# A change to a kernel

A Trainium2 kernel in raw Bass. Each change is traced through the code before it is run; then its result is given, and at the end why.

## The inputs

From the reference program:

~~~python
kernel_name = 'mk_decoder_preln_d1_seqx_r4_d495e4'
~~~

The reference program's inputs, by name, type and shape:

~~~text
x: float32 [2, 1024, 256]
ctx_1024: float32 [2, 154, 256]
fside_Bx16xSxS2_0: float32 [2, 16, 1024, 154]
mask_Bx16xSxS2_bk1: bool [2, 16, 1024, 154]
L0_attn_w_qkv: float32 [256, 768]
L0_attn_w_out: float32 [512, 256]
L0_attn_alpha: float32 [16]
L0_attn_beta: float32 [16]
L0_xattn_Wq: float32 [256, 1024]
L0_xattn_bq: float32 [1024]
L0_xattn_Wk: float32 [256, 1024]
L0_xattn_bk: float32 [1024]
L0_xattn_Wv: float32 [256, 1024]
L0_xattn_bv: float32 [1024]
L0_xattn_Wo: float32 [1024, 256]
L0_xattn_bo: float32 [256]
L0_ffn_gate_w: float32 [8, 256]
L0_ffn_gate_b: float32 [8]
L0_ffn_w1: float32 [8, 256, 352]
L0_ffn_b1: float32 [8, 352]
L0_ffn_w3: float32 [8, 256, 352]
L0_ffn_b3: float32 [8, 352]
L0_ffn_w2: float32 [8, 352, 256]
L0_ffn_b2: float32 [8, 256]
L0_ffn_sw1: float32 [256, 352]
L0_ffn_sb1: float32 [352]
L0_ffn_sw3: float32 [256, 352]
L0_ffn_sb3: float32 [352]
L0_ffn_sw2: float32 [352, 256]
L0_ffn_sb2: float32 [256]
~~~

## The kernel

This version passes the check below. Parts that the changes do not touch are left out, as marked.

~~~python
from collections import namedtuple
from contextlib import ExitStack
import numpy as np
import concourse.bass as bass
from concourse import mybir
ALU = mybir.AluOpType
ACT = mybir.ActivationFunctionType
AX = mybir.AxisListType
F32 = mybir.dt.float32
U8 = mybir.dt.uint8
I32 = mybir.dt.int32
U32 = mybir.dt.uint32
P = 128
B = 2
S = 1024
D = 256
N = B * S
NT = N // P
NCH = 4
# ... lines 20 to 24 left out
NE = 8
F = 352
MT = [(0, 128), (128, 128), (256, 96)]
# ... lines 28 to 36 stand in the diff
NA = 10
ADDS = []
for _s in range(NS):
    if _s not in MIXED:
        ADDS.append((_s, 0))
    elif MIXED.index(_s) % 2:
# ... lines 43 to 50 stand in the diff
    def __init__(self, sem, events):
        self.sem = sem
        self.at = {event: n + 1 for n, event in enumerate(events)}
        self.count = 0
    def __getitem__(self, event):
        return self.at[event]
    def next(self, event):
        self.count += 1
        assert self.at[event] == self.count, (event, self.count)
        return self.sem, 1
class Steps:
    def __init__(self, sem):
        self.sem = sem
        self.count = 0
    def next(self):
        self.count += 1
        return self.sem, 1
# ... lines 68 to 71 left out
    def wait_ge(self, sem, n):
        if n > self.past.get(id(sem), 0):
            self.engine.wait_ge(sem, n)
            self.past[id(sem)] = n
Use = namedtuple("Use", "i e empty filled drained")
class Banks:
# ... lines 78 to 83 left out
    def fill(self, key, i, back):
        e, empty = self.given[i]
# ... lines 86 to 89 left out
    def take(self, key, drains=1):
        i = self.turn % 8
        self.turn += 1
        self.drains[i] += drains
        return self.fill(key, i, i)
# ... lines 95 to 108 left out
TRIOS = [(0, 3), (3, 6), (6, 8)]
ORDER = [2 * j + r for lo, hi in TRIOS for r in range(2) for j in range(lo, hi)]
CROSSED = [ORDER[i ^ (i // 4 % 2)] for i in range(H)]
PHI = [("k", 0), ("k", 1), ("q", 0), ("q", 1)]
PHK = [("k", 0), ("k", 1)]
# ... lines 114 to 122 stand in the diff
    return v.rearrange("(a n) -> a n", a=1).broadcast_to([P, n])
def per_token(v):
    return v.rearrange("p (t a) -> p t a", a=1).broadcast_to([P, 4, NE])
def per_expert(v):
    return v.rearrange("p (a n) -> p a n", a=1).broadcast_to([P, 4, NE])
def by_slot(v, n):
    return v.rearrange("p (s a) -> p s a", a=1).broadcast_to([P, n, NE])
def by_end(v, n):
    return v.rearrange("p (a n) -> p a n", a=1).broadcast_to([P, n, NE])
def decoder(nc, A, xs, out):
    with ExitStack() as ctx:
        def sb(name, shape, dt=F32):
            return ctx.enter_context(nc.sbuf_tensor(name, shape, dt))
        def sem(name):
            return ctx.enter_context(nc.semaphore(name))
        def signal(name, events):
            return Signal(sem(name), events)
        pb = ctx.enter_context(nc.psum_tensor("pb", [P, 8, 512], F32))
        full = [sem(f"full{i}") for i in range(8)]
        free = [sem(f"free{i}") for i in range(8)]
        bank = Banks()
        x = sb("x", [P, NT, D])
        ident = sb("ident", [P, P])
# ... lines 146 to 163 left out
        mx = sb("mx", [P, 4, 4, H])
        gw = sb("gw", [P, 2, 32])
# ... lines 166 to 172 stand in the diff
        tokid = sb("tokid", [P, NT, 4], I32)
        b13 = sb("b13", [P, 2, 3])
        sw1 = sb("sw1", [P, 2, F])
        sw3 = sb("sw3", [P, 2, F])
        sw2 = sb("sw2", [P, 3, D])
        hA0 = sb("hA0", [P, 256])
        hZ = sb("hZ", [P, 3, 256])
        lg = sb("lg", [P, 4, NE])
        ga = sb("ga", [P, 4, NE])
# ... lines 182 to 189 left out
        nti = sb("nti", [P, NE], I32)
        ntf = sb("ntf", [P, NE])
# ... lines 192 to 203 stand in the diff
        vm = [KV[:, a:a + 1024].rearrange("p (h n) -> p h n", h=H) for a in (2464, 3744)]
        vr = [KV[:, a:a + 256].rearrange("p (g n) -> p g n", g=4) for a in (3488, 4768)]
        eb = KV[:, 0:NE * 704]
        ebM = KV[:, NE * 704:(NE + 2) * 704].rearrange("p (g n) -> p g n", g=2)
# ... lines 208 to 215 left out
        ew2 = R3[:, 0:NE * 768]
        wout = sb("wout", [P, 4, D])
# ... lines 218 to 220 left out
        R2 = sb("R2", [P, 7168])
# ... lines 222 to 226 left out
        xsl = R2[:, 0:NR * D].rearrange("p (s r n) -> p s r n", s=NR, r=4)
        xsw = R2[:, 2048:2048 + 4 * NS].rearrange("p (s n) -> p s n", s=NS)
        xsT = R2[:, 2192:2704].rearrange("p (s k r b) -> p s k r b", s=2, r=4, k=2)
        sA = R2[:, 2704:3408].rearrange("p (s n) -> p s n", s=2)
# ... lines 231 to 240 stand in the diff
        kvb = R1[:, 2048:3072].rearrange("p (k n) -> p k n", k=2)
        runs = [R1[:, a:a + 4096].rearrange("p (w j n) -> p w j n", w=2, j=4) for a in (3072, 8192)]
# ... lines 243 to 246 left out
        att = [R1[:, a:a + 2464].rearrange("p (h k) -> p h k", h=H) for a in (4576, 2048, 7040)]
        wts = [KV[:, 5024:7584], R1[:, 9504:12064]]
# ... lines 249 to 263 stand in the diff
        in_cst = sem("in_cst")
        in_bv = sem("in_bv")
        in_x = [sem(f"in_x{c}") for c in range(NCH)]
# ... lines 267 to 273 left out
        in_sm = sem("in_sm")
        in_fs = [sem(f"in_fs{s}") for s in range(2)]
        in_mk = [sem(f"in_mk{s}") for s in range(2)]
        in_ew = sem("in_ew")
        in_ew2 = sem("in_ew2")
# ... lines 279 to 284 stand in the diff
        base_out3 = sem("base_out3")
# ... lines 286 to 313 left out
        gatexp = signal("gatexp", range(NCH))
        gated = signal("gated", range(NCH))
        placed = signal("placed", range(NCH))
# ... lines 317 to 323 stand in the diff
        copied = signal("copied", range(NX))
# ... lines 325 to 330 stand in the diff
        def spent(kc):
# ... lines 332 to 335 left out
        def _(e):
            w = Waits(e)
            def turned(k, c):
                for h in range(2):
# ... lines 340 to 344 left out
                    w.wait_ge(free[u.e], u.empty)
# ... lines 346 to 408 left out
            def divided(c):
                quarters = [bank.take(("div", c, t)) for t in range(4)]
# ... lines 411 to 492 left out
            def product(u8, hf):
# ... lines 494 to 499 left out
                for n in range(8):
                    u, to = uses[n // 2], 64 * (n % 2 ^ n // 4)
                    w.wait_ge(free[u.e], u.empty)
                    e.matmul(pb[to:to + 64, u.i, 0:256], vm[b][:, 8 * hf + n, :], turned_in(n), start=True, stop=False)
                for g in range(2):
                    for r in (0, 2, 1, 3):
                        u, to = uses[2 * g + r // 2], 64 * (r % 2 ^ g)
# ... lines 507 to 645 left out
            place(3)
# ... lines 647 to 656 stand in the diff
                for q in range(2):
                    u = bank.take(("hid", s, q))
                    w.wait_ge(free[u.e], u.empty)
                    for k in range(2):
                        ins = e.matmul(pb[:, u.i, 0:F], xsT[:, s % 2, k, :, :].rearrange("p r b -> p (r b)"),
                                       ew13[:, bass.ds(w_reg[s] * 1408 + q * 704 + k * F, F)],
# ... lines 663 to 678 stand in the diff
                w.wait_ge(hsilu.sem, hsilu[s])
                w.wait_ge(free[u.e], u.empty)
# ... lines 681 to 683 left out
            def results(s):
# ... lines 685 to 687 left out
                w.wait_ge(in_ew2, 272)
                w.wait_ge(unit.sem, unit[0])
                w.wait_ge(free[u.e], u.empty)
                for m, mw in enumerate(HT):
                    ins = e.matmul(pb[:, u.i, 0:D], sT[0:mw, s % 2, m, :],
# ... lines 693 to 708 stand in the diff
                if s == 0:
# ... lines 710 to 722 left out
                if s - 2 in MIXED:
# ... lines 724 to 729 stand in the diff
            def turned(k, c):
# ... lines 731 to 735 left out
                for h in range(2):
                    u = bank["xnT", k, c, h]
                    w.wait_ge(full[u.i], u.filled)
                    e.copy(xnT[:, r, h, :], pb[:, u.i, :]).then_inc(free[u.i], 1)
            def normalise(k, c):
                n = NORMS.index((k, c))
                if n >= 2:
                    d = bank[("xnT", *NORMS[n - 2], 1)]
                    w.wait_ge(full[d.i], d.filled)
                    w.wait_ge(to_xs, 128 * sum(kc[0] == 3 for kc in NORMS[:n - 1]))
# ... lines 746 to 916 left out
            def silu(s):
                w.wait_ge(hmul.sem, hmul[s])
                e.activation(sZ[:, s % 2, :], sZ[:, s % 2, :], ACT.Silu).then_inc(*hsilu.next(s))
            def hidden_turned(s):
# ... lines 921 to 923 left out
                    w.wait_ge(full[d.i], d.filled)
# ... lines 925 to 955 stand in the diff
                    v = e.value_load(prow[0:1, ex:ex + 1], min_val=ex * RG, max_val=ex * RG + N)
                    e.dma_start(xs[bass.ds(v, P), :], A["pad"][ex * P:(ex + 1) * P, :]).then_inc(pad_xs, 16)
# ... lines 958 to 975 stand in the diff
                    shared_silu(3, 1)
                if s < NS:
# ... lines 978 to 980 left out
                if s == 0:
# ... lines 982 to 996 stand in the diff
            w = Waits(e)
            def stats(k, c, lo=0, hi=4):
# ... lines 999 to 1040 left out
                e.tensor_scalar(dec2[:, :, :], dec2[:, :, :], 1.0, None, ALU.add).then_inc(*decay.next("add"))
                w.wait_ge(decay.sem, decay["add"])
# ... lines 1043 to 1124 left out
            def scores(t, groups=range(3)):
# ... lines 1126 to 1133 left out
                for g in groups:
                    lo, hi = TRIOS[g]
# ... lines 1136 to 1187 left out
            def step(op, *args, **kw):
                w.wait_ge(chain.sem, chain.count)
                op(*args, **kw).then_inc(*chain.next())
# ... lines 1191 to 1194 left out
            def gate(c, amid=None):
# ... lines 1196 to 1227 left out
                w.wait_ge(chain.sem, chain.count)
                e.tensor_tensor(gt[:, :, :], o1[:, 4 * c:4 * c + 4, :], o2[:, 4 * c:4 * c + 4, :], ALU.add
                                ).then_inc(*gated.next(c))
            def place(c):
# ... lines 1232 to 1237 left out
                         ALU.add)
                p4 = pb[:, u.i, 0:32].rearrange("p (t n) -> p t n", t=4)
# ... lines 1240 to 1246 stand in the diff
                w.wait_ge(chain.sem, chain.count)
                e.tensor_copy(pos[:, c, :, :], posf[:, :, :]).then_inc(*placed.next(c))
# ... lines 1249 to 1321 left out
            for u8 in range(1, NU):
# ... lines 1323 to 1369 left out
                if u8 in (2, 4, 6):
                    stats(3, u8 // 2 - 1, 0, 2)
                if u8 < 7:
                    attended(u8 - 1)
            def rows_turned(s):
# ... lines 1375 to 1380 stand in the diff
            stats(3, 3, 0, 2)
# ... lines 1382 to 1384 left out
            n_e = cnt[:, 4, :]
# ... lines 1386 to 1407 left out
            w.wait_ge(chain.sem, chain.count)
            e.tensor_copy(sei[:, :, 0:NA], seA).then_inc(*slots.next("early"))
            shared_out(2, 1)
            logits(3)
            gate(3, lambda: shared_act(3, 0))
# ... lines 1413 to 1429 stand in the diff
                step(e.tensor_tensor_scan, end[:, :], ones[:, 0:NE], ntf[:, :], 0.0, ALU.mult, ALU.add)
                step(e.tensor_scalar, end[:, :], end[:, :], float(NF - NA), None, ALU.min)
# ... lines 1432 to 1437 left out
            def late_slots():
# ... lines 1439 to 1445 left out
                step(e.tensor_tensor, ntf2[:, 0:m], se[:, 0, 1:m + 1], se[:, 0, 0:m], ALU.is_gt)
                step(e.scalar_tensor_tensor, out=need[:, NA + 1:NF], in0=ntf2[:, 0:m], scalar=16.0,
# ... lines 1448 to 1474 stand in the diff
                f = FULL.index(s)
                w.wait_ge(slots.sem, slots["early" if f < NA else "late"])
                b_reg[s] = e.value_load(sei[0:1, 0, f:f + 1], min_val=0, max_val=NE - 1)
            def hidden(s):
# ... lines 1479 to 1491 left out
                w.wait_ge(free[v.i], v.drained)
# ... lines 1493 to 1499 stand in the diff
                    u = bank["hid", s, q]
# ... lines 1501 to 1506 left out
                e.tensor_tensor(sZ[:, i2, :], sZ[:, i2, :], sA[:, i2, :], ALU.mult).then_inc(*hmul.next(s))
            def results(s):
                u = bank["y", s]
# ... lines 1510 to 1522 stand in the diff
            for s in range(NS + 2):
                if s + 1 < NS:
# ... lines 1525 to 1536 left out
                    late_jumps()
# ... lines 1538 to 1546 stand in the diff
        def _(e):
# ... lines 1548 to 1586 left out
            def scatter_rows(c, k, i):
                e.indirect_dma_start(
                    out=xs, out_offset=bass.IndirectOffsetOnAxis(ap=pos[:, c, k, i:i + 1].bitcast(U32), axis=0),
                    in_=xn[:, NORMS.index((3, c)) % 2, i, :], in_offset=None).then_inc(to_xs, 16)
            def second_weights(c):
                w.wait_ge(to_xs, 128 * c + 64)
                w.wait_ge(in_sm, 224)
                b2 = NORMS.index((3, c)) % 2
                e.tensor_copy(xn[:, b2, :, D + 1:D + 3].bitcast(I32), tokid[:, 4 * c:4 * c + 4, 2:4])
                e.tensor_copy(xn[:, b2, :, D + 3], wsel[:, 1, :]).then_inc(*second.next(c))
                w.wait_ge(second.sem, second[c])
            def scatter(c, between=None):
                w.wait_ge(placed.sem, placed[c])
                w.wait_ge(to_xs, 128 * c)
                for i in range(4):
                    scatter_rows(c, 0, i)
                if between is not None:
# ... lines 1604 to 1607 left out
            def add_sb2(c):
                w.wait_ge(in_sm, 224)
# ... lines 1610 to 1659 left out
            w.wait_ge(to_xs, 128 * 2)
# ... lines 1661 to 1669 left out
            w.wait_ge(to_xs, 128 * 3)
# ... lines 1671 to 1673 left out
            w.wait_ge(base_out, 80)
# ... lines 1675 to 1680 stand in the diff
                if follows:
                    f = FULL.index(s)
                    w.wait_ge(slots.sem, slots["early" if f < NA else "late"])
# ... lines 1684 to 1692 left out
                if k or FULL.index(s) >= NA:
                    w.wait_ge(base_out3, 16)
# ... lines 1695 to 1704 stand in the diff
            xv = A["x"].rearrange("b (t p) d -> p (b t) d", p=P)
# ... lines 1706 to 1728 left out
            e.dma_start(wout[:, :, :], A["L0_attn_w_out"].rearrange("(k p) n -> p k n", p=P)).then_inc(in_wout, 16)
# ... lines 1730 to 1733 left out
            e.dma_start(boB[:, :], rows(A["L0_xattn_bo"], D)).then_inc(in_wo, 16)
            e.dma_start(bvT[:, :], A["bvT"]).then_inc(in_bv, 16)
            e.dma_start(gw[:, :, :], A["gateT"]).then_inc(in_sm, 16)
# ... lines 1737 to 1743 stand in the diff
            e.dma_start(sw1[:, :, :], A["L0_ffn_sw1"].rearrange("(k p) n -> p k n", p=P)).then_inc(in_sm, 16)
            e.dma_start(sw3[:, :, :], A["L0_ffn_sw3"].rearrange("(k p) n -> p k n", p=P)).then_inc(in_sm, 16)
            e.dma_start(sw2[:, 0:2, :], A["L0_ffn_sw2"][0:256].rearrange("(k p) n -> p k n", p=P)).then_inc(in_sm, 16)
            e.dma_start(sw2[0:96, 2, :], A["L0_ffn_sw2"][256:352]).then_inc(in_sm, 16)
            e.dma_start(sb2B, rows(A["L0_ffn_sb2"], D)).then_inc(in_sm, 16)
            e.dma_start(tri, A["tri"]).then_inc(in_sm, 16)
            e.dma_start(xs[NE * RG:XROWS, :], A["pad"][NE * P:, :]).then_inc(pad_xs, 16)
            for key in (("con", B - 1, 2), ("pj", 3, "q", 1)):
                d = bank[key]
                w.wait_ge(full[d.i], d.filled)
            def fetch_w13(lo, hi):
                for ex in range(lo, hi):
                    for q, wm in enumerate(("L0_ffn_w1", "L0_ffn_w3")):
                        e.dma_start(ew13[:, ex * 1408 + q * 704:ex * 1408 + q * 704 + 704].rearrange(
                            "p (k n) -> p k n", k=2), A[wm][ex].rearrange("(k p) n -> p k n", p=P)).then_inc(in_ew, 16)
            def fetch_w2():
                for ex in range(NE):
                    e.dma_start(ew2[:, ex * 768:ex * 768 + 512].rearrange("p (k n) -> p k n", k=2),
                                A["L0_ffn_w2"][ex, 0:256].rearrange("(k p) n -> p k n", p=P)).then_inc(in_ew2, 16)
                    e.dma_start(ew2[0:96, ex * 768 + 512:ex * 768 + 768], A["L0_ffn_w2"][ex, 256:352]
                                ).then_inc(in_ew2, 16)
                e.dma_start(ew2[96:97, :].rearrange("a (e n) -> a e n", e=NE)[:, :, 512:768],
                            A["L0_ffn_b2"].rearrange("(a e) n -> a e n", a=1)).then_inc(in_ew2, 16)
            def fetch_eb(lo, hi):
                e.dma_start(eb[:, lo * 704:hi * 704], A["ebias"][:, lo * 704:hi * 704].broadcast_to(
                    [P, (hi - lo) * 704])).then_inc(in_ew, 16)
            def base(c, to):
                d = bank["so", c, 1, 1]
                w.wait_ge(free[d.i], d.drained)
                e.dma_start(out[c * CT:c * CT + CT, :].rearrange("(t p) d -> p t d", p=P),
                            x[:, 4 * c:4 * c + 4, :]).then_inc(to, 16)
# ... lines 1775 to 1796 stand in the diff
                if t >= 2:
                    fetch_side(t)
                fetch_mask(t)
                if t == 4:
                    for lo in (N, 2 * N):
                        hi = min(lo + N, ZROWS)
                        e.dma_start(out[lo:hi, :], A["x"].rearrange("b s d -> (b s) d")[0:hi - lo, :]
                                    ).then_inc(base_out, 16)
# ... lines 1805 to 1826 left out
            w.wait_ge(to_xs, 128 * 3)
            w.wait_ge(slots.sem, slots["early"])
# ... lines 1829 to 1832 left out
            for s in range(NR, NA):
                read(s)
                if s == NR:
                    base(3, base_out3)
# ... lines 1837 to 1845 stand in the diff
                w.wait_ge(to_out[a % 2], added(a))
def layout(inputs):
# ... lines 1848 to 1876 left out
    o["selT"] = np.tile(sel.transpose(2, 1, 0), (4, 1, 1))
# ... lines 1878 to 1884 stand in the diff
    o["tokid"] = np.ascontiguousarray(np.stack([tok, tok, tok + N, tok], axis=2))
    pad = np.zeros((ZROWS - 2 * N, XW), np.float32)
# ... lines 1887 to 1895 left out
def kernel(**inputs):
# ... lines 1897 to 1904 left out
    xs = nc.dram_tensor("xs_dram", (XROWS, XW), F32, kind="Internal").ap()
# ... lines 1906 to 1908 left out
~~~

## The check

Each version is built for the chip and then run in the instruction-level simulator with its race detector on. The run must end, and the outputs must be finite and agree with the reference within bounds. A version can fail by a data race, a semaphore race, a deadlock, NaN or inf, wrong values, a read of memory that it has not written, or a refusal by the build. The simulator fills memory that was never written with NaN and refuses most reads of bytes that still belong to an earlier tile. The race detector takes semaphore waits and drains, with what follows from them, as order. Queue order serves between TensorE's matmuls and transposes, except in the row-tile case below; on another engine it does not order a compute instruction's write after an earlier compute instruction's read, whatever the distance. It also counts as data races, when nothing orders them, two engines on one PSUM bank and 32-partition quadrant, reads included; two matmuls from different row tiles of one tiling mode into one bank and quadrant; and two Pool instructions in which different Q7 cores both read or both write the same 16 partitions, the cores being counted from each operand's start partition. A wait on an engine's compute instruction covers its earlier compute instructions. Most reads of SBUF or PSUM bytes last written under another tensor's name are refused, padding included.

## Change 1, to the kernel above

~~~diff
--- before.py
+++ after.py
@@ -28,9 +28,11 @@
 HT = [128, 128, 97]
 BIG = 3.0e38
 RG = 17 * P
-NF = 2 * N // P
-MIXED = (14, 16, 22, 24)
+NF = 28
+MIXED = (11, 14, 17, 20, 23, 26)
 NX = len(MIXED)
+NQ = 4 * NX
+NY = 8
 NS = NF + NX
 FULL = [s for s in range(NS) if s not in MIXED]
 XW = D + 4
@@ -43,8 +45,10 @@
         _pair = MIXED[MIXED.index(_s) - 1], _s
         ADDS += [(m, k) for k in (1, 2) for m in _pair]
 ADD = {sk: a for a, sk in enumerate(ADDS)}
-XROWS = NE * RG + 2 * NX * P
-ZROWS = 2 * N + NE * P + 2 * NX * P
+IDLE = 2 * P
+XROWS = NE * RG + IDLE + NQ * 32
+ZROWS = 2 * N + NE * P + IDLE + NQ * 32
+FETCH = {(6, 0): 0, (7, 0): 1, (10, 0): 2, (13, 0): 3, (11, 2): 4, (17, 1): 5}
 NU = NT // 2
 NR = 8
 class Signal:
@@ -114,9 +118,9 @@
 SPLIT = [(1, 0), (3, 3)]
 SHARED = [(c, half) for c in range(NCH) for half in range(2)]
 def rows_read(s):
-    return 16 * sum(8 if r in MIXED else 4 for r in range(s % NR, s + 1, NR))
+    return 64 * sum(r not in MIXED for r in range(s % NR, s + 1, NR))
 def meta_read(s):
-    return 16 * sum(2 if r in MIXED else 1 for r in range(s % NR, s + 1, NR))
+    return 16 * sum(r not in MIXED for r in range(s % NR, s + 1, NR))
 def heads_of(t):
     return [(0, 8), (8, H)] if t in (0, 14) else [(0, H)]
 def rows(v, n):
@@ -166,7 +170,10 @@
         gl = sb("gl", [P, P])
         gbB = sb("gbB", [P, NE])
         iot = sb("iot", [P, NE])
-        eoff = sb("eoff", [P, NE])
+        places = sb("places", [P, NE + 5])
+        eoff = places[:, 0:NE]
+        quarter = places[:, NE:NE + 4]
+        inner = places[:, NE + 4:NE + 5]
         slot = sb("slot", [P, NF])
         pace = sb("pace", [P, NF])
         need = sb("need", [P, NF], I32)
@@ -192,12 +199,13 @@
         end = sb("end", [P, NE])
         early = sb("early", [P, NE])
         ntf2 = sb("ntf2", [P, NF - NA])
-        n64 = sb("n64", [P, NE])
+        n32 = sb("n32", [P, NE])
         late = sb("late", [P, NE])
         whole = sb("whole", [P, NE])
         jump = sb("jump", [P, NE])
         sei = sb("sei", [P, 2, NF], I32)
-        hei = sb("hei", [P, 2, 2 * NX], I32)
+        hei = sb("hei", [P, NQ], I32)
+        fetched = sb("fetched", [P, 2, NX], I32)
         prow = sb("prow", [P, NE], I32)
         KV = sb("KV", [P, NE * 960])
         kT = KV[:, 0:2464].rearrange("p (b j n) -> p b j n", b=B, j=8)
@@ -231,10 +239,11 @@
         sZ = R2[:, 3408:4112].rearrange("p (s n) -> p s n", s=2)
         sT = R2[:, 4112:4880].rearrange("p (s m q) -> p s m q", s=2, m=3)
         cmp_ = R2[:, 4880:4880 + (NF - NA) * NE].rearrange("p (s n) -> p s n", s=NF - NA)
-        cmpH = R2[:, 5056:5056 + 2 * NX * NE].rearrange("p (s n) -> p s n", s=2 * NX)
-        se = R2[:, 5120:5120 + 2 * (NF - NA)].rearrange("p (i s) -> p i s", i=2)
-        seH = R2[:, 5168:5168 + 4 * NX].rearrange("p (i s) -> p i s", i=2)
-        sM = R2[:, 5248:5248 + D * NX].rearrange("p (i n) -> p i n", i=NX)
+        se = R2[:, 5024:5024 + 2 * (NF - NA)].rearrange("p (i s) -> p i s", i=2)
+        seH = R2[:, 5064:5064 + 2 * NQ].rearrange("p (i s) -> p i s", i=2)
+        cmpH = R2[:, 5120:5120 + NQ * NE].rearrange("p (s n) -> p s n", s=NQ)
+        seQ = R2[:, 5312:5312 + 2 * NX].rearrange("p (i s) -> p i s", i=2)
+        sM = R2[:, 5376:5376 + D * NX].rearrange("p (i n) -> p i n", i=NX)
         R1 = sb("R1", [P, 12288])
         qb = R1[:, 0:1024].rearrange("p (k n) -> p k n", k=2)
         kb = R1[:, 1024:2048].rearrange("p (k n) -> p k n", k=2)
@@ -249,15 +258,20 @@
         cmpA = R1[:, 12064:12064 + NA * NE].rearrange("p (s n) -> p s n", s=NA)
         seA = R1[:, 12192:12192 + 2 * NA].rearrange("p (i s) -> p i s", i=2)
         ew13 = R1[:, 0:NE * 1408]
-        sY = R1[:, 11264:12288].rearrange("p (s n) -> p s n", s=4)
         xf = x[:, :, :].rearrange("p t d -> p (t d)")
         xnf = xn[:, :, :, :].rearrange("p b i n -> p (b i n)")
         xnTf = xnT[:, :, :, :].rearrange("p r k n -> p (r k n)")
         wqf = wq[:, :, :].rearrange("p k n -> p (k n)")
         wof = wo[:, :, :].rearrange("p j n -> p (j n)")
+        wutf = wout[:, :, :].rearrange("p j n -> p (j n)")
+        sY = [R1[:, a:a + D] for a in range(11264, 12288, D)] + [v[:, a:a + D] for v, a in (
+            (wof, 1536), (wof, 1792), (xf, 3584), (xf, 3840))]
         mw13 = [[v[:, a:a + 1408].rearrange("p (q k n) -> p q k n", q=2, k=2) for v, a in sides]
-                for sides in (((xf, 0), (xf, 1408)), ((wqf, 0), (wof, 0)))]
-        mw2 = [[v[:, a:a + 768].rearrange("p (m n) -> p m n", m=3) for a in (0, 768)] for v in (xnf, xnTf)]
+                for sides in (((wqf, 0), (xnf, 0), (xnTf, 0)), ((xf, 0), (xf, 1408), (xnTf, 1408)))]
+        mw2 = [[v[:, 0:768].rearrange("p (m n) -> p m n", m=3) for v in sides]
+               for sides in ((wof, wof[:, 768:1536], sw2[:, :, :].rearrange("p m n -> p (m n)")),
+                             (xf[:, 2816:3584], wutf, hZ[:, :, :].rearrange("p m n -> p (m n)")))]
+        xg = xnf[:, 1408:1408 + 2 * XW].rearrange("p (g n) -> p g n", g=2)
         in_id = sem("in_id")
         in_ctx = sem("in_ctx")
         in_bqk = sem("in_bqk")
@@ -279,6 +293,8 @@
         in_row = [sem(f"in_row{i}") for i in range(NR)]
         in_meta = [sem(f"in_meta{i}") for i in range(NR)]
         in_bias = [sem(f"in_bias{g}") for g in range(2)]
+        in_mrow = [sem(f"in_mrow{g}") for g in range(2)]
+        in_mw2 = [sem(f"in_mw2{g}") for g in range(2)]
         to_xs = sem("to_xs")
         pad_xs = sem("pad_xs")
         base_out = sem("base_out")
@@ -317,7 +333,7 @@
         second = signal("second", range(NCH))
         chain = Steps(sem("chain"))
         prows = signal("prows", [0])
-        slots = signal("slots", ["early", "late", "halves"])
+        slots = signal("slots", ["early", "late", "quarters", "fetched"])
         hBs = signal("hBs", [(half, m) for half in range(2) for m in range(3)])
         hAs = signal("hAs", [(c, h, m) for c, h in SHARED if c != 2 for m in range(3)])
         hZs = signal("hZs", [(c, h, m) for c, h in SHARED for m in range(3)])
@@ -325,6 +341,7 @@
         hmul = signal("hmul", range(NS))
         hsilu = signal("hsilu", range(NS))
         rowsT = signal("rowsT", range(NS))
+        noted = signal("noted", MIXED)
         unit = signal("unit", [0])
         def added(a):
             return 16 * (a // 2 + 1)
@@ -647,10 +664,23 @@
             w_reg = {}
             def expert(s):
                 if s in MIXED:
+                    n = 4 * MIXED.index(s)
+                    w.wait_ge(slots.sem, slots["quarters"])
+                    w_reg[s] = e.value_load(hei[0:1, n:n + 1], min_val=0, max_val=NE - 1)
                     return
                 f = FULL.index(s)
                 w.wait_ge(slots.sem, slots["early" if f < NA else "late"])
                 w_reg[s] = e.value_load(sei[0:1, 0, f:f + 1], min_val=0, max_val=NE - 1)
+            def rows_mixed(s):
+                i = MIXED.index(s)
+                u = bank.take(("xg", s))
+                w.wait_ge(in_mrow[i % 2], 16 * (i // 2 + 1))
+                w.wait_ge(free[u.e], u.empty)
+                for k in range(2):
+                    ins = e.transpose(pb[:, u.i, k * P:(k + 1) * P],
+                                      xg[:, i % 2, 0:D].rearrange("p (q k f) -> p k q f", q=4, k=2)[:, k, :, :],
+                                      ident[:, :])
+                ins.then_inc(full[u.i], 1)
             def hidden(s):
                 w.wait_ge(rowsT.sem, rowsT[s])
                 w.wait_ge(in_ew, 304)
@@ -663,16 +693,19 @@
                                        start=(k == 0), stop=(k == 1))
                     ins.then_inc(full[u.i], 1)
             def hidden_mixed(s):
-                g = MIXED.index(s) % 2
+                i = MIXED.index(s)
                 w.wait_ge(rowsT.sem, rowsT[s])
-                w.wait_ge(copied.sem, copied[MIXED.index(s)])
+                w.wait_ge(in_ew, 304)
+                w.wait_ge(copied.sem, copied[i])
                 for q in range(2):
                     u = bank.take(("hid", s, q))
                     w.wait_ge(free[u.e], u.empty)
                     for k in range(2):
-                        for h in range(2):
-                            ins = e.matmul(pb[64 * h:64 * h + 64, u.i, 0:F], xsT[:, s % 2, k, 2 * h:2 * h + 2, :].rearrange("p r b -> p (r b)"),
-                                           mw13[g][h][:, q, k, :], start=(k == 0), stop=(k == 1))
+                        e.matmul(pb[0:32, u.i, 0:F], xsT[:, s % 2, k, 0, :],
+                                 ew13[:, bass.ds(w_reg[s] * 1408 + q * 704 + k * F, F)], start=(k == 0), stop=(k == 1))
+                        for h in range(1, 4):
+                            ins = e.matmul(pb[32 * h:32 * h + 32, u.i, 0:F], xsT[:, s % 2, k, h, :],
+                                           mw13[i % 2][h - 1][:, q, k, :], start=(k == 0), stop=(k == 1))
                     ins.then_inc(full[u.i], 1)
             def hidden_turned(s):
                 u = bank.take(("hT", s))
@@ -693,16 +726,20 @@
                                    ew2[0:mw, bass.ds(w_reg[s] * 768 + m * D, D)], start=(m == 0), stop=(m == 2))
                 ins.then_inc(full[u.i], 1)
             def results_mixed(s):
-                g = MIXED.index(s) % 2
+                i = MIXED.index(s)
                 u = bank.take(("y", s))
                 d = bank["hT", s]
                 w.wait_ge(free[d.i], d.drained)
+                w.wait_ge(in_ew2, 272)
+                w.wait_ge(in_mw2[i % 2], 96 * (i // 2 + 1))
                 w.wait_ge(unit.sem, unit[0])
                 w.wait_ge(free[u.e], u.empty)
                 for m, mw in enumerate(HT):
-                    for h in range(2):
-                        ins = e.matmul(pb[64 * h:64 * h + 64, u.i, 0:D], sT[0:mw, s % 2, m, 64 * h:64 * h + 64],
-                                       mw2[g][h][0:mw, m, :], start=(m == 0), stop=(m == 2))
+                    e.matmul(pb[0:32, u.i, 0:D], sT[0:mw, s % 2, m, 0:32],
+                             ew2[0:mw, bass.ds(w_reg[s] * 768 + m * D, D)], start=(m == 0), stop=(m == 2))
+                    for h in range(1, 4):
+                        ins = e.matmul(pb[32 * h:32 * h + 32, u.i, 0:D], sT[0:mw, s % 2, m, 32 * h:32 * h + 32],
+                                       mw2[i % 2][h - 1][0:mw, m, :], start=(m == 0), stop=(m == 2))
                 ins.then_inc(full[u.i], 1)
             shared_out(3, 0)
             for s in range(NS + 2):
@@ -724,6 +761,8 @@
                     results_mixed(s - 2)
                 elif s >= 2 and s != NS:
                     results(s - 2)
+                if s + 2 in MIXED:
+                    rows_mixed(s + 2)
         @block.scalar
         def _(e):
             w = Waits(e)
@@ -925,31 +964,25 @@
                 w.wait_ge(full[u.i], u.filled)
                 e.copy(sT[:, s % 2, 0:2, :], pb[:, u.i, 0:256].rearrange("p (m q) -> p m q", m=2))
                 e.copy(sT[0:96, s % 2, 2, :], pb[0:96, u.i, 256:384]).then_inc(free[u.i], 1)
-            def copy_weights(i, part):
-                g, h, q = i % 2, part // 2, part % 2
-                if part == 0:
-                    w.wait_ge(slots.sem, slots["halves"])
-                    w.wait_ge(in_ew2, 272)
+            def copy_weights(i, h):
+                if h == 1:
+                    w.wait_ge(slots.sem, slots["quarters"])
+                    w.wait_ge(in_ew, 304)
                     w.wait_ge(base_out, 80)
                     w.wait_ge(base_out3, 16)
                     w.wait_ge(to_xs, 128 * NCH)
                     d = bank["so", 3, 1, 1]
                     w.wait_ge(full[d.i], d.filled)
                     if i >= 2:
-                        d = bank["y", MIXED[i - 2]]
+                        d = bank["hid", MIXED[i - 2], 1]
                         w.wait_ge(full[d.i], d.filled)
-                n = 2 * i + h
-                v = e.value_load(hei[0:1, 0, n:n + 1], min_val=0, max_val=NE - 1)
-                if q == 0:
-                    e.dma_start(ebM[64 * h:64 * h + 64, g, :], A["ebias"][:, bass.ds(v * 704, 704)].broadcast_to([64, 704])
-                                ).then_inc(in_bias[g], 16)
-                e.copy(mw13[g][h][:, q, :, :].rearrange("p k n -> p (k n)"), ew13[:, bass.ds(v * 1408 + q * 704, 704)])
-                if q == 0:
-                    e.copy(mw2[g][h][:, 0:2, :].rearrange("p m n -> p (m n)"), ew2[:, bass.ds(v * 768, 512)])
-                else:
-                    ins = e.copy(mw2[g][h][0:97, 2, :], ew2[0:97, bass.ds(v * 768 + 512, 256)])
-                    if h == 1:
-                        ins.then_inc(*copied.next(i))
+                n = 4 * i + h
+                v = e.value_load(hei[0:1, n:n + 1], min_val=0, max_val=NE - 1)
+                for q in range(2):
+                    ins = e.copy(mw13[i % 2][h - 1][:, q, :, :].rearrange("p k n -> p (k n)"),
+                                 ew13[:, bass.ds(v * 1408 + q * 704, 704)])
+                if h == 3:
+                    ins.then_inc(*copied.next(i))
             def close_rows(lo, hi):
                 w.wait_ge(prows.sem, prows[0])
                 for ex in range(lo, hi):
@@ -958,18 +991,10 @@
             def read_meta(s):
                 if s >= NR:
                     w.wait_ge(in_meta[s % NR], meta_read(s - NR))
-                if s in MIXED:
-                    w.wait_ge(slots.sem, slots["halves"])
-                    for h in range(2):
-                        n = 2 * MIXED.index(s) + h
-                        v = e.value_load(hei[0:1, 1, n:n + 1], min_val=0, max_val=XROWS - 64)
-                        e.dma_start(xsw[64 * h:64 * h + 64, s, :], xs[bass.ds(v, 64), D:XW]
-                                    ).then_inc(in_meta[s % NR], 16)
-                else:
-                    f = FULL.index(s)
-                    w.wait_ge(slots.sem, slots["early" if f < NA else "late"])
-                    v = e.value_load(sei[0:1, 1, f:f + 1], min_val=0, max_val=XROWS - P)
-                    e.dma_start(xsw[:, s, :], xs[bass.ds(v, P), D:XW]).then_inc(in_meta[s % NR], 16)
+                f = FULL.index(s)
+                w.wait_ge(slots.sem, slots["early" if f < NA else "late"])
+                v = e.value_load(sei[0:1, 1, f:f + 1], min_val=0, max_val=XROWS - P)
+                e.dma_start(xsw[:, s, :], xs[bass.ds(v, P), D:XW]).then_inc(in_meta[s % NR], 16)
             shared_first(3, 1)
             for s in range(NS + 1):
                 if s == 0:
@@ -982,15 +1007,12 @@
                     w.wait_ge(to_xs, 128 * 3)
                     read_meta(0)
                     read_meta(1)
-                if s + 2 == FULL[NA]:
-                    w.wait_ge(to_xs, 128 * NCH)
-                    w.wait_ge(pad_xs, 16 + 16 * NE)
-                if s + 2 < NS:
+                if s + 2 < NA:
                     read_meta(s + 2)
                 if 1 <= s <= 4:
                     close_rows(2 * s - 2, 2 * s)
                 for i, m in enumerate(MIXED):
-                    if m - 5 <= s < m - 1:
+                    if m - 4 <= s < m - 1:
                         copy_weights(i, s - (m - 5))
         @block.vector
         def _(e):
@@ -1240,7 +1262,7 @@
                 w.wait_ge(chain.sem, chain.count)
                 e.tensor_tensor(ga[:, :, :], p4, cnt[:, 0:4, :], ALU.add).then_inc(free[u.i], 1)
                 w.wait_ge(free[u.i], u.drained)
-                step(e.tensor_tensor, ga[:, :, :], ga[:, :, :], per_expert(eoff[:, :]), ALU.add)
+                step(e.tensor_tensor, ga[:, :, :], ga[:, :, :], per_expert(eoff), ALU.add)
                 for i, ox in enumerate((o1, o2)):
                     step(e.tensor_tensor, gt[:, :, :], ga[:, :, :], ox[:, 4 * c:4 * c + 4, :], ALU.mult)
                     step(e.tensor_reduce, posf[:, i, :], gt[:, :, :], AX.X, ALU.add)
@@ -1375,6 +1397,15 @@
                 if s >= 2:
                     d = bank["hid", s - 2, 1]
                     w.wait_ge(full[d.i], d.filled)
+                if s in MIXED:
+                    i = MIXED.index(s)
+                    u = bank["xg", s]
+                    w.wait_ge(in_mrow[i % 2], 16 * (i // 2 + 1))
+                    e.tensor_copy(xsw[:, s, :].bitcast(I32), xg[:, i % 2, D:XW].bitcast(I32)).then_inc(*noted.next(s))
+                    w.wait_ge(full[u.i], u.filled)
+                    e.tensor_copy(xsT[:, s % 2, :, :, :].rearrange("p k r b -> p (k r b)"), pb[:, u.i, 0:D]
+                                  ).then_inc(*rowsT.next(s))
+                    return
                 w.wait_ge(in_row[s % NR], rows_read(s))
                 e.transpose(xsT[:, s % 2, :, :, :], xsl[:, s % NR, :, :].rearrange("p r (k f) -> p k r f", k=2)
                             ).then_inc(*rowsT.next(s))
@@ -1413,17 +1444,17 @@
             shared_act(3, 1)
             rows_turned(0)
             place(3)
-            step(e.tensor_tensor, ntf[:, :], n_e, eoff[:, :], ALU.add)
+            step(e.tensor_tensor, ntf[:, :], n_e, eoff, ALU.add)
             w.wait_ge(chain.sem, chain.count)
             e.tensor_copy(prow[:, :], ntf[:, :]).then_inc(*prows.next(0))
             shared_out(3, 0)
             def late_ends():
                 w.wait_ge(prows.sem, prows[0])
-                step(e.tensor_scalar, ntf[:, :], n_e, 63.0, None, ALU.add)
+                step(e.tensor_scalar, ntf[:, :], n_e, 31.0, None, ALU.add)
                 step(e.tensor_copy, nti[:, :], ntf[:, :])
-                step(e.tensor_single_scalar, nti[:, :], nti[:, :], 6, ALU.logical_shift_right)
-                step(e.tensor_copy, n64[:, :], nti[:, :])
-                step(e.tensor_single_scalar, nti[:, :], nti[:, :], 1, ALU.logical_shift_right)
+                step(e.tensor_single_scalar, nti[:, :], nti[:, :], 5, ALU.logical_shift_right)
+                step(e.tensor_copy, n32[:, :], nti[:, :])
+                step(e.tensor_single_scalar, nti[:, :], nti[:, :], 2, ALU.logical_shift_right)
                 step(e.tensor_copy, ntf[:, :], nti[:, :])
                 step(e.tensor_tensor, ntf[:, :], ntf[:, :], early[:, :], ALU.subtract)
             def late_jumps():
@@ -1448,27 +1479,34 @@
                      in1=pace[:, NA:NF - 1], op0=ALU.mult, op1=ALU.add)
                 w.wait_ge(chain.sem, chain.count)
                 e.tensor_copy(sei[:, :, NA:NF], se).then_inc(*slots.next("late"))
-            def halves_ends():
+            def quarters_ends():
                 w.wait_ge(slots.sem, slots["late"])
-                step(e.scalar_tensor_tensor, out=ntf[:, :], in0=whole[:, :], scalar=-2.0, in1=n64[:, :],
-                     op0=ALU.mult, op1=ALU.add)
+                step(e.tensor_scalar, whole[:, :], whole[:, :], 4.0, None, ALU.mult)
+                step(e.tensor_tensor, ntf[:, :], n32[:, :], whole[:, :], ALU.subtract)
                 step(e.tensor_tensor_scan, end[:, :], ones[:, 0:NE], ntf[:, :], 0.0, ALU.mult, ALU.add)
-                step(e.tensor_scalar, jump[:, :], whole[:, :], -2.0, float(2 * RG // P), ALU.mult, ALU.add)
-                step(e.tensor_tensor, jump[:, :], jump[:, :], ntf[:, :], ALU.subtract)
-                step(e.scalar_tensor_tensor, out=jump[:, 0:NE - 1], in0=whole[:, 1:NE], scalar=2.0,
-                     in1=jump[:, 0:NE - 1], op0=ALU.mult, op1=ALU.add)
-                step(e.tensor_scalar, jump[:, NE - 1:NE], jump[:, NE - 1:NE], float(2 * NX), None, ALU.add)
-                step(e.tensor_tensor, cmpH, by_slot(slot[:, 0:2 * NX], 2 * NX), by_end(end[:, :], 2 * NX), ALU.is_ge)
-            def halves_slots():
+                step(e.tensor_tensor, jump[:, :], whole[:, :], ntf[:, :], ALU.add)
+                step(e.tensor_scalar, jump[:, :], jump[:, :], -1.0, float(RG // 32), ALU.mult, ALU.add)
+                step(e.tensor_tensor, jump[:, 0:NE - 1], jump[:, 0:NE - 1], whole[:, 1:NE], ALU.add)
+                step(e.tensor_scalar, jump[:, NE - 1:NE], jump[:, NE - 1:NE], float(IDLE // 32), None, ALU.add)
+                step(e.tensor_tensor, cmpH, by_slot(slot[:, 0:NQ], NQ), by_end(end[:, :], NQ), ALU.is_ge)
+            def quarters_slots():
                 step(e.tensor_reduce, seH[:, 0, :], cmpH, AX.X, ALU.add)
-                step(e.tensor_tensor, cmpH, cmpH, by_end(jump[:, :], 2 * NX), ALU.mult)
+                step(e.tensor_tensor, cmpH, cmpH, by_end(jump[:, :], NQ), ALU.mult)
                 step(e.tensor_reduce, seH[:, 1, :], cmpH, AX.X, ALU.add)
-                step(e.tensor_tensor, seH[:, 1, :], seH[:, 1, :], slot[:, 0:2 * NX], ALU.add)
-                step(e.tensor_scalar, seH[:, 1, :], seH[:, 1, :], whole[:, 0:1], whole[:, 0:1], ALU.add, ALU.add)
-                step(e.tensor_scalar, seH[:, 1, :], seH[:, 1, :], 64.0, None, ALU.mult)
+                step(e.tensor_tensor, seH[:, 1, :], seH[:, 1, :], slot[:, 0:NQ], ALU.add)
+                step(e.tensor_scalar, seH[:, 1, :], seH[:, 1, :], whole[:, 0:1], 32.0, ALU.add, ALU.mult)
                 step(e.tensor_scalar, seH[:, 0, :], seH[:, 0, :], float(NE - 1), None, ALU.min)
                 w.wait_ge(chain.sem, chain.count)
-                e.tensor_copy(hei[:, :, :], seH).then_inc(*slots.next("halves"))
+                e.tensor_copy(hei[:, :], seH[:, 0, :]).then_inc(*slots.next("quarters"))
+            def quarters_rows():
+                w.wait_ge(slots.sem, slots["quarters"])
+                q4 = seH[:, :, :].rearrange("p i (s h) -> p (i s) h", h=4)
+                step(e.tensor_tensor, q4, q4, quarter.rearrange("p (a h) -> p a h", a=1).broadcast_to([P, 2 * NX, 4]),
+                     ALU.mult)
+                step(e.tensor_reduce, seQ[:, :, :].rearrange("p i s -> p (i s)"), q4, AX.X, ALU.add)
+                step(e.tensor_scalar, seQ[:, 1, :], seQ[:, 1, :], inner, None, ALU.add)
+                w.wait_ge(chain.sem, chain.count)
+                e.tensor_copy(fetched[:, :, :], seQ).then_inc(*slots.next("fetched"))
             w.wait_ge(in_ew, 304)
             b_reg = {}
             def bias_of(s):
@@ -1493,7 +1531,7 @@
                 e.tensor_tensor(sZ[:, i2, :], sZ[:, i2, :], sA[:, i2, :], ALU.mult).then_inc(*hmul.next(s))
             def hidden_mixed(s):
                 i2, g = s % 2, MIXED.index(s) % 2
-                w.wait_ge(in_bias[g], 32 * (MIXED.index(s) // 2 + 1))
+                w.wait_ge(in_bias[g], 16 * (MIXED.index(s) // 2 + 1))
                 d = bank["hT", s - 2]
                 w.wait_ge(full[d.i], d.filled)
                 for q, sX in enumerate((sA, sZ)):
@@ -1510,13 +1548,17 @@
                 w.wait_ge(full[u.i], u.filled)
                 if s in MIXED:
                     y = sM[:, MIXED.index(s), :]
+                    w.wait_ge(noted.sem, noted[s])
                 else:
                     f = FULL.index(s)
-                    y = sY[:, f % 4, :]
-                    if f >= 4:
-                        a = ADD[FULL[f - 4], 0]
+                    y = sY[f % NY]
+                    if f >= NY:
+                        a = ADD[FULL[f - NY], 0]
                         w.wait_ge(to_out[a % 2], added(a))
-                w.wait_ge(in_meta[s % NR], meta_read(s))
+                    if f == NY - 2:
+                        w.wait_ge(base_out, 80)
+                        w.wait_ge(base_out3, 16)
+                    w.wait_ge(in_meta[s % NR], meta_read(s))
                 e.tensor_scalar(y, pb[:, u.i, 0:D], xsw[:, s, 3:4], None, ALU.mult).then_inc(free[u.i], 1)
             e.memset(sT[96:97, :, 2, :], 1.0).then_inc(*unit.next(0))
             bias_of(0)
@@ -1538,9 +1580,11 @@
                 if s == 4:
                     late_slots()
                 if s == 5:
-                    halves_ends()
+                    quarters_ends()
                 if s == 6:
-                    halves_slots()
+                    quarters_slots()
+                if s == 7:
+                    quarters_rows()
                 if s + 1 < NS and s + 1 not in MIXED:
                     bias_of(s + 1)
         @block.gpsimd
@@ -1675,6 +1719,22 @@
             def add(a, rows, to):
                 e.indirect_dma_start(out=out, out_offset=bass.IndirectOffsetOnAxis(ap=to.bitcast(U32), axis=0),
                                      in_=rows, in_offset=None, compute_op=ALU.add).then_inc(to_out[a % 2], 16)
+            def fetch_mixed(i):
+                w.wait_ge(slots.sem, slots["fetched"])
+                w.wait_ge(to_xs, 128 * NCH)
+                w.wait_ge(pad_xs, 16 + 16 * NE)
+                if i >= 2:
+                    w.wait_ge(noted.sem, noted[MIXED[i - 2]])
+                    d = bank["xg", MIXED[i - 2]]
+                    w.wait_ge(full[d.i], d.filled)
+                    w.wait_ge(hmul.sem, hmul[MIXED[i - 2]])
+                e.indirect_dma_start(out=xg[:, i % 2, :], out_offset=None, in_=xs,
+                                     in_offset=bass.IndirectOffsetOnAxis(ap=fetched[:, 1, i:i + 1].bitcast(U32), axis=0)
+                                     ).then_inc(in_mrow[i % 2], 16)
+                e.indirect_dma_start(out=ebM[:, i % 2, :], out_offset=None,
+                                     in_=A["ebias"].rearrange("a (e n) -> (a e) n", e=NE),
+                                     in_offset=bass.IndirectOffsetOnAxis(ap=fetched[:, 0, i:i + 1].bitcast(U32), axis=0)
+                                     ).then_inc(in_bias[i % 2], 16)
             for a, (s, k) in enumerate(ADDS):
                 before = ADDS[a - 1] if a else None
                 follows = a > 2 and k == 0 and before[1] == 0 and s != FULL[NA]
@@ -1695,10 +1755,12 @@
                 if k:
                     add(a, sM[:, MIXED.index(s), :], xsw[:, s, k:k + 1])
                 else:
-                    add(a, sY[:, FULL.index(s) % 4, :], xsw[:, s, 0:1])
+                    add(a, sY[FULL.index(s) % NY], xsw[:, s, 0:1])
                 if a == 0:
                     for i in range(4):
                         scatter_rows(3, 1, i)
+                if (s, k) in FETCH:
+                    fetch_mixed(FETCH[s, k])
         @block.sync
         def _(e):
             w = Waits(e)
@@ -1737,7 +1799,7 @@
             e.dma_start(gbB[:, :], rows(A["L0_ffn_gate_b"], NE)).then_inc(in_sm, 16)
             e.dma_start(b13[:, :, :], A["b13"]).then_inc(in_sm, 16)
             e.dma_start(iot[:, :], A["iota"]).then_inc(in_sm, 16)
-            e.dma_start(eoff[:, :], A["eoff"]).then_inc(in_sm, 16)
+            e.dma_start(places[:, :], A["places"]).then_inc(in_sm, 16)
             e.dma_start(slot[:, :], A["slot"]).then_inc(in_sm, 16)
             e.dma_start(pace[:, :], A["pace"]).then_inc(in_sm, 16)
             e.dma_start(tokid[:, :, :], A["tokid"]).then_inc(in_sm, 16)
@@ -1775,22 +1837,31 @@
             def read(s):
                 if s >= NR:
                     w.wait_ge(rowsT.sem, rowsT[s - NR])
-                if s in MIXED:
-                    w.wait_ge(slots.sem, slots["halves"])
-                    for h in range(2):
-                        n = 2 * MIXED.index(s) + h
-                        v = e.value_load(hei[0:1, 1, n:n + 1], min_val=0, max_val=XROWS - 64)
-                        for q in range(4):
-                            e.dma_start(xsl[32 * q:32 * q + 32, s % NR, 2 * h:2 * h + 2, :],
-                                        xs[bass.ds(v, 64), 64 * q:64 * q + 64].rearrange("(r b) n -> b r n", r=2)
-                                        ).then_inc(in_row[s % NR], 16)
-                else:
-                    f = FULL.index(s)
-                    v = e.value_load(sei[0:1, 1, f:f + 1], min_val=0, max_val=XROWS - P)
-                    for q in range(4):
-                        e.dma_start(xsl[32 * q:32 * q + 32, s % NR, :, :],
-                                    xs[bass.ds(v, P), 64 * q:64 * q + 64].rearrange("(r b) n -> b r n", r=4)
-                                    ).then_inc(in_row[s % NR], 16)
+                f = FULL.index(s)
+                v = e.value_load(sei[0:1, 1, f:f + 1], min_val=0, max_val=XROWS - P)
+                for q in range(4):
+                    e.dma_start(xsl[32 * q:32 * q + 32, s % NR, :, :],
+                                xs[bass.ds(v, P), 64 * q:64 * q + 64].rearrange("(r b) n -> b r n", r=4)
+                                ).then_inc(in_row[s % NR], 16)
+                if s >= NA:
+                    w.wait_ge(in_meta[s % NR], meta_read(s - NR))
+                    e.dma_start(xsw[:, s, :], xs[bass.ds(v, P), D:XW]).then_inc(in_meta[s % NR], 16)
+            def fetch_w2_mixed(i):
+                w.wait_ge(slots.sem, slots["quarters"])
+                w.wait_ge(in_ew2, 272)
+                d = bank["so", 3, 1, 1]
+                w.wait_ge(full[d.i], d.filled)
+                w.wait_ge(base_out, 80)
+                w.wait_ge(base_out3, 16)
+                if i >= 2:
+                    d = bank["y", MIXED[i - 2]]
+                    w.wait_ge(full[d.i], d.filled)
+                for h in range(1, 4):
+                    v = e.value_load(hei[0:1, 4 * i + h:4 * i + h + 1], min_val=0, max_val=NE - 1)
+                    to = mw2[i % 2][h - 1]
+                    e.dma_start(to[:, 0:2, :].rearrange("p m n -> p (m n)"), ew2[:, bass.ds(v * 768, 512)]
+                                ).then_inc(in_mw2[i % 2], 16)
+                    e.dma_start(to[0:97, 2, :], ew2[0:97, bass.ds(v * 768 + 512, 256)]).then_inc(in_mw2[i % 2], 16)
             for t in range(2):
                 fetch_side(t)
             for t in range(NT):
@@ -1837,9 +1908,11 @@
             w.wait_ge(slots.sem, slots["late"])
             w.wait_ge(to_xs, 128 * NCH)
             w.wait_ge(pad_xs, 16 + 16 * NE)
-            w.wait_ge(slots.sem, slots["halves"])
             for s in range(NA, NS):
-                read(s)
+                if s not in MIXED:
+                    read(s)
+                if s - 5 in MIXED:
+                    fetch_w2_mixed(MIXED.index(s - 5))
             w.wait_ge(base_out, 80)
             w.wait_ge(base_out3, 16)
             for a in (len(ADDS) - 2, len(ADDS) - 1):
@@ -1878,7 +1951,9 @@
     o["ident"] = np.eye(P, dtype=np.float32)
     o["cst"] = np.tile(np.array([1e-5, -0.5, -1.0, 0.0], np.float32), (P, 1))
     o["tri"] = np.triu(np.ones((P, P), np.float32), 1)
-    o["eoff"] = np.tile(np.arange(NE).astype(np.float32) * RG, (P, 1))
+    p = np.arange(P)
+    o["places"] = np.concatenate([np.tile(np.arange(NE) * RG, (P, 1)), p[:, None] // 32 == np.arange(4),
+                                  p[:, None] % 32], axis=1).astype(np.float32)
     o["pace"] = np.tile(np.array([16 * ((ADD[s, 0] - 1) // 2) for s in FULL[1:]] + [0], np.float32), (P, 1))
     o["slot"] = np.tile(np.arange(NF).astype(np.float32), (P, 1))
     tok = np.arange(N, dtype=np.int32).reshape(NT, P).T
~~~

### Trace

1. The diff, hunk by hunk.
 - Constants: NF=28, MIXED=(11,14,17,20,23,26), NX=6, NQ=24, NY=8, IDLE=256; XROWS and ZROWS; the FETCH table.
 - `rows_read` and `meta_read` skip mixed slots.
 - `places` replaces `eoff` (with `quarter`, `inner`); `n32`, one-row `hei`, new `fetched`.
 - R2 offsets for `se`, `seH`, `cmpH`, `seQ`, `sM`.
 - `sY` becomes eight pieces; `mw13` and `mw2` get three sides; `xg` lies in `xnf`.
 - Semaphores `in_mrow`, `in_mw2`, `noted`; `slots` events renamed.
 - Tensor: `expert`, `rows_mixed` (new bank key "xg"), `hidden_mixed`, `results_mixed`, a call at `s + 2`.
 - Scalar: `copy_weights` for h=1..3, `read_meta` only for s<NA.
 - Vector: mixed branch of `rows_turned`, quarter arithmetic, `results`.
 - Pool: `fetch_mixed`. Sync: `read`, `fetch_w2_mixed`, loop. Layout: `places`.

2. R2 offsets. `cmp_` runs 4880 to 4880+18*8=5024; `se` to 5060; `seH` 5064 to 5112; `cmpH` 5120 to 5312; `seQ` to 5324; `sM` 5376 to 6912, below 7168. `xsw` needs 4*34=136 columns from 2048 and ends before 2192. No overlap.

3. Does 28 full plus 24 quarter slots suffice, and do the row numbers stay inside `xs`? The sum of n32 is at most 135 (4096 rows are 128 quarters, plus at most 7 by rounding). With the full slots capped at 28, at most 135-112=23 quarters remain; below the cap at most 3*8=24. At least 26 full slots are used, so at most two idle ones, which IDLE=2*P holds. The jumps add RG//32=68 per expert and the last one 8 for IDLE, so slot 23 idle starts at quarter 544+8+23=575 at most, row 18400, and ends at 18432=XROWS at most. It fits.

4. Quarter index arithmetic. `q4` has shape [P,12,4] (i stride 24 equals 6*4, so the merge is legal). The mask picks h=p//32, the reduce gives expert and row, and `inner` adds p%32. `quarters_rows` overwrites `seH` only after `w.wait_ge(slots.sem, slots["quarters"])`, which covers the copy into `hei`. Closed.

5. Is the transposed `xg` laid out like `xsT`? Column q*64+k*32+f of `xg` goes to partition q*32+f, PSUM column k*128+row, and row is r*32+b. `xsT` is (k r b) on partition 32q+f. It matches, 256 fp32 columns in one bank.

6. Buffer reuse. `copy_weights` waits for `to_xs` 512, `base_out` 80, `base_out3` 16 and the last shared-output bank before it writes into `xf`, `xnf`, `xnTf` and `wqf`; for i>=2 it waits for the "hid" fill of slot i-2. `fetch_w2_mixed` waits for `full` of "y" of i-2, and each fetch adds 6*16=96, as the tensor wait says. `sY[6]` and `sY[7]` in `xf` are preceded by `if f == NY - 2:` with both base waits. The declarations of `xnT` and `wo` are left out, so their widths cannot be checked.

7. `xg` refill. `fetch_mixed(i)` for i>=2 waits for `noted`, `full` of "xg" and `hmul` of slot i-2, so the metadata copy, the transposes and the bias read of that half are over. Mixed fetch i=2 comes after add (10,0); it needs `hmul[11]`, which vector reaches without that fetch. i=4 at (11,2) needs `hmul[17]`, and the fetch for 17 was issued at (10,0). No cycle there.

8. Sync: `read(16)` needs `rowsT[8]`, then fetches W2 for slot 11, whose results come in iteration 13. `read(19)` needs `rowsT[11]`, which needs `in_mrow[0]` from add (6,0). i=5 runs at s=31, below NS=34. No cycle by these waits alone.

9. PSUM bank accounting for the new key. Tensor does `u = bank.take(("xg", s))`, and `take` has `drains=1` with `self.drains[i] += drains`. So each "xg" use promises one increment of `free[i]`. Who gives it? The consumer is `rows_turned` on vector: after `w.wait_ge(full[u.i], u.filled)` it runs `e.tensor_copy(xsT[...], pb[:, u.i, 0:D])` and ends that with `.then_inc(*rowsT.next(s))`, then returns. The metadata copy before it increments `noted`. Neither touches `free[u.i]`.

10. Could another line give that increment? "xg" appears elsewhere only in `fetch_mixed`, which waits on `full`. Lines outside the diff are unchanged and cannot name this key; their own increments balanced their own takes before. Compare "hid", "hT" and "y": the printed consumers end with `.then_inc(free[u.i], 1)`, as `results` does with its `e.tensor_scalar(y, ...)` and `hidden_turned` with its last copy. The body of `fill` is partly left out, but `take` passes `self.fill(key, i, i)`, so the empty threshold of the next use comes from the same bank's count, and `free[u.e]` is that bank's semaphore.

11. Run it by hand. At tensor iteration s=9 `rows_mixed(11)` takes bank b, with D earlier drains on it. Its count becomes D+1. `free[b]` reaches D, which lets the transposes run; vector copies them and leaves `free[b]` at D. Each further iteration takes two "hid", one "hT" and one "y" bank, round robin over eight, and iteration 12 takes one more for slot 14. Eight takes later, about iteration 11 or 12, a use gets bank b with an empty threshold of D+1. Tensor stands at `w.wait_ge(free[u.e], u.empty)`. That later use's own drain cannot come first, since its matmul has not run.

12. What the stall reaches: vector waits for `full` of that bank, scalar for the products behind it, Pool for the results, sync for `rowsT`. Nothing else raises `free[b]`, on any schedule.

13. Other places, briefly. The 32-row matmuls write column tiles at 0, 32, 64 and 96 with all 128 contraction rows, so no different row tiles meet in one bank; `results_mixed` uses 128, 128, 97 rows in turn, as the full slots do. `meta_read` for sync's late reads counts only full slots, e.g. `meta_read(11)` is 16, from slot 3. These hold.

14. Weighing: the arithmetic, layouts and lifetimes that can be checked hold up. The missing drain of the "xg" bank is certain, met shortly after the first mixed slot's rows are transposed. The forecast is that tensor waits for ever on a free count that is one short, and the run ends in a deadlock.

Verdict before the run: it deadlocks (chance of passing: 6 in 100).

### Result

The version was refused by the build.

~~~text
AssertionError: matmul: the stationary operand (lhsT) lowers to [[2080, 128], [64, 4], [1, 32]], which must be a [K, M] pattern with exactly one free dimension (got 3 dims including the partition dim); slice or rearrange lhsT so its free dims merge (the compiler back end: "RHS AP can only have one free dimension")
  line 1981, in kernel: decoder(nc, aps, xs, out)
  line 352, in decoder: @block.tensor
  line 765, in _: rows_mixed(s + 2)
  line 680, in rows_mixed: ins = e.transpose(pb[:, u.i, k * P:(k + 1) * P],
~~~

## Trying a fix

The message refuses the stationary operand of the transpose in `rows_mixed`. With `xg` split as `"p (q k f) -> p k q f"` and one `k` picked, four runs of 32 columns remain, 64 apart: `[64, 4], [1, 32]` under `[2080, 128]`. The step is 64 while a run is 32 long, so the two free dimensions cannot merge. The change set this off with its `rows_mixed` slice. A repair can hand over one run of 32 at a time, and it still has to put column `64*q + 32*k + f` on partition `32*q + f`, as the weights expect. Eight transposes, each into partitions `32*q` to `32*q + 32`, do so. Steps 9 to 12 also found the missing "xg" drain, which the build stop hides. The PSUM copy can raise `free[u.i]` if the metadata copy follows it and raises `rowsT`, which then also serves for `noted`.

~~~diff
--- before.py
+++ after.py
@@ -342,5 +342,4 @@
         hsilu = signal("hsilu", range(NS))
         rowsT = signal("rowsT", range(NS))
-        noted = signal("noted", MIXED)
         unit = signal("unit", [0])
         def added(a):
@@ -678,7 +677,8 @@
                 w.wait_ge(free[u.e], u.empty)
                 for k in range(2):
-                    ins = e.transpose(pb[:, u.i, k * P:(k + 1) * P],
-                                      xg[:, i % 2, 0:D].rearrange("p (q k f) -> p k q f", q=4, k=2)[:, k, :, :],
-                                      ident[:, :])
+                    for q in range(4):
+                        a = 64 * q + 32 * k
+                        ins = e.transpose(pb[32 * q:32 * q + 32, u.i, k * P:(k + 1) * P],
+                                          xg[:, i % 2, a:a + 32], ident[:, :])
                 ins.then_inc(full[u.i], 1)
             def hidden(s):
@@ -1402,8 +1402,8 @@
                     u = bank["xg", s]
                     w.wait_ge(in_mrow[i % 2], 16 * (i // 2 + 1))
-                    e.tensor_copy(xsw[:, s, :].bitcast(I32), xg[:, i % 2, D:XW].bitcast(I32)).then_inc(*noted.next(s))
                     w.wait_ge(full[u.i], u.filled)
                     e.tensor_copy(xsT[:, s % 2, :, :, :].rearrange("p k r b -> p (k r b)"), pb[:, u.i, 0:D]
-                                  ).then_inc(*rowsT.next(s))
+                                  ).then_inc(free[u.i], 1)
+                    e.tensor_copy(xsw[:, s, :].bitcast(I32), xg[:, i % 2, D:XW].bitcast(I32)).then_inc(*rowsT.next(s))
                     return
                 w.wait_ge(in_row[s % NR], rows_read(s))
@@ -1549,5 +1549,5 @@
                 if s in MIXED:
                     y = sM[:, MIXED.index(s), :]
-                    w.wait_ge(noted.sem, noted[s])
+                    w.wait_ge(rowsT.sem, rowsT[s])
                 else:
                     f = FULL.index(s)
@@ -1725,5 +1725,5 @@
                 w.wait_ge(pad_xs, 16 + 16 * NE)
                 if i >= 2:
-                    w.wait_ge(noted.sem, noted[MIXED[i - 2]])
+                    w.wait_ge(rowsT.sem, rowsT[MIXED[i - 2]])
                     d = bank["xg", MIXED[i - 2]]
                     w.wait_ge(full[d.i], d.filled)
~~~

Each stationary slice now has one free dimension of 32, all 128 rows take part, and the four quarters land in separate column tiles, so no row tiles meet. Every "xg" use gives its one drain, and `rowsT` on the later metadata copy covers the PSUM copy before it. The risks are a build rule on transposes into a partition offset, and faults in left-out widths or in the new slot arithmetic that the refusal hid. A pass is somewhat likelier than not. Chance of passing: 62 in 100.

The patched version was refused by the build.

~~~text
DOES NOT COMPILE: (Matmult: I-2829)Source Kernel "kernel:"File "kernel.py",line 681 [INTERNAL_ERROR] [NCC_IBIR151] PSUM partition on transpose matrix multiplication outputs must be 0, got partition 32 instead!
[cut]
~~~

### A second try, on top of the first

The refusal of the three-dimensional `lhsT` is gone, so the first cause held, but the patch fell short: its own transposes into column tiles now meet another rule, and the bank accounting has not run yet. The message, cut after its first frames, says that the PSUM partition of a transpose output must be 0 and that 32 was given. The first patch writes `pb[32 * q:32 * q + 32, ...]`, so `q == 1` is the first to break the rule. It binds transposes; the printed matmuls of `product` and `hidden_mixed` write at partitions above 0. A plain matmul with the same `xg` slice as `lhsT` and `ident` as moving operand gives `xg.T @ ident`, the same block in the same place. It needs `start=True, stop=True` on each, since every block is a sum of its own.

~~~diff
--- before.py
+++ after.py
@@ -679,6 +679,6 @@
                     for q in range(4):
                         a = 64 * q + 32 * k
-                        ins = e.transpose(pb[32 * q:32 * q + 32, u.i, k * P:(k + 1) * P],
-                                          xg[:, i % 2, a:a + 32], ident[:, :])
+                        ins = e.matmul(pb[32 * q:32 * q + 32, u.i, k * P:(k + 1) * P],
+                                       xg[:, i % 2, a:a + 32], ident[:, :], start=True, stop=True)
                 ins.then_inc(full[u.i], 1)
             def hidden(s):
~~~

A matmul of 128 contraction rows into a 32-partition column tile is the form that `hidden_mixed` uses, so the build should take it. The second `start` in a quadrant clears bits and leaves the data. New here is that a row holding NaN would spread through the products with zero, so the fetched rows must all be written, idle ones included. Left-out widths and the new waits remain untested, which keeps the odds moderate. Chance of passing: 66 in 100.

The patched version passed the check.

The run confirms that the build takes the patched operands and that the whole patched version ends with right values; it was not run on a chip. The patch cures both refusals for the check. The added drain was tested only together with the rest. Given up are the pair of true transposes, now eight products with `ident`, and the separate `noted` signal: the metadata copy now waits for the "xg" bank to fill.

## Why change 1 failed

The deciding rule comes from the build's message: a stationary operand may have only one free dimension. It reaches a transpose because the Trainium skill, on its page "TensorE: Matmul & The Clock Gate", gives it as `out = in.T @ identity`, which makes the data `lhsT`. Before the change no TensorE transpose touched these rows: vector's `e.transpose` took them from `xsl` straight to `xsT`.

For the hidden drain the rule is the kernel's own: each `take` with its default `drains=1` needs one increment of `free[u.i]`. The body of `fill`, which sets the threshold of the next use, is partly left out, so this is read from `take` and from the printed consumers.

On a chip. The build refuses this version, so no program exists and nothing reaches a chip.

The trace in hindsight. Step 5 is where the refusal was missed. It checks that "Column q*64+k*32+f of `xg` goes to partition q*32+f" and ends with "It matches", so it assumed that TensorE accepts this view as the transposed operand. The strides needed to doubt that were in the step. In `hidden` the printed stationary operand `xsT[...].rearrange("p r b -> p (r b)")` is merged into one free dimension; no step tested the new operand the same way. Step 14 carried the miss on: its forecast that the run ends in a deadlock is false, as the build refused the version before any run.

Steps 9 to 12 found a second fault in the code that the build never let run: the "xg" take promises a drain that no line gives. The patched version adds it and passes, but no run had the legal operand without the drain, so the deadlock itself was not seen. A refusal at build time comes before any deadlock.

To carry over. When a change adds a TensorE transpose or matmul on a rearranged view, write out the [step, count] pairs of the stationary operand (for a transpose, the data) and check that its free dimensions merge into one, and that a transpose's PSUM output starts at partition 0, before tracing any run-time order.
